# DLRM tower: single gather buffer, prologue transposes, and a software-pipelined tile loop across all five engines

A Trainium2 kernel in raw Bass, reviewed for correctness before it was run.

## The reference

~~~python
import numpy as np
import jax
import jax.numpy as jnp
def _softmax(x, axis=-1):
    return jax.nn.softmax(x, axis=axis)
def _gelu(x):
    return jax.nn.gelu(x, approximate=True)
def _silu(x):
    return jax.nn.silu(x)
def _sigmoid(x):
    return jax.nn.sigmoid(x)
def _layernorm(x, axis=-1, eps=1e-05):
    m = jnp.mean(x, axis=axis, keepdims=True)
    v = jnp.var(x, axis=axis, keepdims=True)
    return (x - m) / jnp.sqrt(v + eps)
def _scatter_add(tgt, idx, src, axis=0):
    return tgt.at[idx].add(src)
def _segment_sum(src, seg, n):
    return jax.ops.segment_sum(src, seg, n)
kernel_name = 'mk_dlrm_tower_d1_rec_r8_51092c'
def setup_inputs(seed: int=0):
    np.random.seed(seed)
    _w = jnp.asarray
    def _rec_inputs():
        import jax
        import jax.numpy as jnp
        _tk = jax.random.key(seed)
        ids = jnp.stack([jax.random.randint(jax.random.fold_in(_tk, 200 + f), (512,), 0, v, jnp.int32) for f, v in enumerate([12500, 1000, 12500, 1250, 125000, 1000, 1250, 1000, 12500, 1250, 1250, 1250, 1000, 1250, 12500, 1000, 12500, 12500, 1250, 12500, 1000, 1000, 1000, 1000, 1250, 12500])], axis=1)
        tbl_0 = 0.05 * jax.random.normal(jax.random.fold_in(_tk, 500 + 0), (12500, 128), jnp.float32)
        tbl_1 = 0.05 * jax.random.normal(jax.random.fold_in(_tk, 500 + 1), (1000, 128), jnp.float32)
        tbl_2 = 0.05 * jax.random.normal(jax.random.fold_in(_tk, 500 + 2), (12500, 128), jnp.float32)
        tbl_3 = 0.05 * jax.random.normal(jax.random.fold_in(_tk, 500 + 3), (1250, 128), jnp.float32)
        tbl_4 = 0.05 * jax.random.normal(jax.random.fold_in(_tk, 500 + 4), (125000, 128), jnp.float32)
        tbl_5 = 0.05 * jax.random.normal(jax.random.fold_in(_tk, 500 + 5), (1000, 128), jnp.float32)
        tbl_6 = 0.05 * jax.random.normal(jax.random.fold_in(_tk, 500 + 6), (1250, 128), jnp.float32)
        tbl_7 = 0.05 * jax.random.normal(jax.random.fold_in(_tk, 500 + 7), (1000, 128), jnp.float32)
        tbl_8 = 0.05 * jax.random.normal(jax.random.fold_in(_tk, 500 + 8), (12500, 128), jnp.float32)
        tbl_9 = 0.05 * jax.random.normal(jax.random.fold_in(_tk, 500 + 9), (1250, 128), jnp.float32)
        tbl_10 = 0.05 * jax.random.normal(jax.random.fold_in(_tk, 500 + 10), (1250, 128), jnp.float32)
        tbl_11 = 0.05 * jax.random.normal(jax.random.fold_in(_tk, 500 + 11), (1250, 128), jnp.float32)
        tbl_12 = 0.05 * jax.random.normal(jax.random.fold_in(_tk, 500 + 12), (1000, 128), jnp.float32)
        tbl_13 = 0.05 * jax.random.normal(jax.random.fold_in(_tk, 500 + 13), (1250, 128), jnp.float32)
        tbl_14 = 0.05 * jax.random.normal(jax.random.fold_in(_tk, 500 + 14), (12500, 128), jnp.float32)
        tbl_15 = 0.05 * jax.random.normal(jax.random.fold_in(_tk, 500 + 15), (1000, 128), jnp.float32)
        tbl_16 = 0.05 * jax.random.normal(jax.random.fold_in(_tk, 500 + 16), (12500, 128), jnp.float32)
        tbl_17 = 0.05 * jax.random.normal(jax.random.fold_in(_tk, 500 + 17), (12500, 128), jnp.float32)
        tbl_18 = 0.05 * jax.random.normal(jax.random.fold_in(_tk, 500 + 18), (1250, 128), jnp.float32)
        tbl_19 = 0.05 * jax.random.normal(jax.random.fold_in(_tk, 500 + 19), (12500, 128), jnp.float32)
        tbl_20 = 0.05 * jax.random.normal(jax.random.fold_in(_tk, 500 + 20), (1000, 128), jnp.float32)
        tbl_21 = 0.05 * jax.random.normal(jax.random.fold_in(_tk, 500 + 21), (1000, 128), jnp.float32)
        tbl_22 = 0.05 * jax.random.normal(jax.random.fold_in(_tk, 500 + 22), (1000, 128), jnp.float32)
        tbl_23 = 0.05 * jax.random.normal(jax.random.fold_in(_tk, 500 + 23), (1000, 128), jnp.float32)
        tbl_24 = 0.05 * jax.random.normal(jax.random.fold_in(_tk, 500 + 24), (1250, 128), jnp.float32)
        tbl_25 = 0.05 * jax.random.normal(jax.random.fold_in(_tk, 500 + 25), (12500, 128), jnp.float32)
        _rk = jax.random.fold_in(_tk, 7)
        r_dense_features = -0.000292821 + 1.00034 * jax.random.normal(jax.random.fold_in(_rk, 101), (512, 128), jnp.float32)
        W_top1 = 0.0405887 * jax.random.normal(jax.random.fold_in(_tk, 801), (607, 512), jnp.float32)
        W_top2 = 0.0441942 * jax.random.normal(jax.random.fold_in(_tk, 802), (512, 256), jnp.float32)
        W_top3 = 0.0625 * jax.random.normal(jax.random.fold_in(_tk, 803), (256, 1), jnp.float32)
        b_top1 = jnp.zeros((512,), jnp.float32)
        b_top2 = jnp.zeros((256,), jnp.float32)
        return (r_dense_features, ids, tbl_0, tbl_1, tbl_2, tbl_3, tbl_4, tbl_5, tbl_6, tbl_7, tbl_8, tbl_9, tbl_10, tbl_11, tbl_12, tbl_13, tbl_14, tbl_15, tbl_16, tbl_17, tbl_18, tbl_19, tbl_20, tbl_21, tbl_22, tbl_23, tbl_24, tbl_25, W_top1, b_top1, W_top2, b_top2, W_top3)
    r_dense_features, ids, tbl_0, tbl_1, tbl_2, tbl_3, tbl_4, tbl_5, tbl_6, tbl_7, tbl_8, tbl_9, tbl_10, tbl_11, tbl_12, tbl_13, tbl_14, tbl_15, tbl_16, tbl_17, tbl_18, tbl_19, tbl_20, tbl_21, tbl_22, tbl_23, tbl_24, tbl_25, W_top1, b_top1, W_top2, b_top2, W_top3 = _rec_inputs()
    def _L0_rec_setup():
        import jax, jax.numpy as jnp
        import numpy as np
        F = 26
        _TRIU_I, _TRIU_J = np.triu_indices(F + 1, k=1)
        key = jax.random.key(seed)
        k1, k2 = jax.random.split(key)
        B, D = (4096, 128)
        dense_features = jax.random.normal(k1, (B, D), dtype=jnp.float32)
        sparse_features = jax.random.normal(k2, (B, F, D), dtype=jnp.float32)
        return {'dense_features': dense_features, 'sparse_features': sparse_features}
    _L0_rec_all = _L0_rec_setup()
    _L0_rec_in = {k: v for k, v in _L0_rec_all.items() if k in ()}
    del _L0_rec_all
    return {'r_dense_features': r_dense_features, 'ids': ids, 'tbl_0': tbl_0, 'tbl_1': tbl_1, 'tbl_2': tbl_2, 'tbl_3': tbl_3, 'tbl_4': tbl_4, 'tbl_5': tbl_5, 'tbl_6': tbl_6, 'tbl_7': tbl_7, 'tbl_8': tbl_8, 'tbl_9': tbl_9, 'tbl_10': tbl_10, 'tbl_11': tbl_11, 'tbl_12': tbl_12, 'tbl_13': tbl_13, 'tbl_14': tbl_14, 'tbl_15': tbl_15, 'tbl_16': tbl_16, 'tbl_17': tbl_17, 'tbl_18': tbl_18, 'tbl_19': tbl_19, 'tbl_20': tbl_20, 'tbl_21': tbl_21, 'tbl_22': tbl_22, 'tbl_23': tbl_23, 'tbl_24': tbl_24, 'tbl_25': tbl_25, 'W_top1': W_top1, 'b_top1': b_top1, 'W_top2': W_top2, 'b_top2': b_top2, 'W_top3': W_top3}
def reference(r_dense_features, ids, tbl_0, tbl_1, tbl_2, tbl_3, tbl_4, tbl_5, tbl_6, tbl_7, tbl_8, tbl_9, tbl_10, tbl_11, tbl_12, tbl_13, tbl_14, tbl_15, tbl_16, tbl_17, tbl_18, tbl_19, tbl_20, tbl_21, tbl_22, tbl_23, tbl_24, tbl_25, W_top1, b_top1, W_top2, b_top2, W_top3):
    import jax
    import jax.numpy as jnp
    def _L0_rec_ref(dense_features, sparse_features):
        import jax, jax.numpy as jnp
        import numpy as np
        F = 26
        _TRIU_I, _TRIU_J = np.triu_indices(F + 1, k=1)
        combined = jnp.concatenate([dense_features[:, None, :], sparse_features], axis=1)
        interactions = jnp.einsum('bfd,bgd->bfg', combined, combined)
        interactions_flat = interactions[:, _TRIU_I, _TRIU_J]
        return jnp.concatenate([dense_features, interactions_flat], axis=1)
    e = jnp.stack([tbl_0[ids[:, 0]], tbl_1[ids[:, 1]], tbl_2[ids[:, 2]], tbl_3[ids[:, 3]], tbl_4[ids[:, 4]], tbl_5[ids[:, 5]], tbl_6[ids[:, 6]], tbl_7[ids[:, 7]], tbl_8[ids[:, 8]], tbl_9[ids[:, 9]], tbl_10[ids[:, 10]], tbl_11[ids[:, 11]], tbl_12[ids[:, 12]], tbl_13[ids[:, 13]], tbl_14[ids[:, 14]], tbl_15[ids[:, 15]], tbl_16[ids[:, 16]], tbl_17[ids[:, 17]], tbl_18[ids[:, 18]], tbl_19[ids[:, 19]], tbl_20[ids[:, 20]], tbl_21[ids[:, 21]], tbl_22[ids[:, 22]], tbl_23[ids[:, 23]], tbl_24[ids[:, 24]], tbl_25[ids[:, 25]]], axis=1)
    z = _L0_rec_ref(r_dense_features, e)
    z = z.reshape(z.shape[0], -1)
    h = jnp.concatenate([z, r_dense_features], axis=1)
    h = jnp.maximum(h @ W_top1 + b_top1, 0.0)
    h = jnp.maximum(h @ W_top2 + b_top2, 0.0)
    y = h @ W_top3
    return y
_drawn_inputs = setup_inputs
def setup_inputs(seed=0):
    import zlib
    import numpy as np
    out = dict(_drawn_inputs(seed))
    spreads = {'b_top1': (0.0, 0.1), 'b_top2': (0.0, 0.1)}
    factors = {}
    for name, (base, spread) in spreads.items():
        noise = np.random.default_rng([zlib.crc32(name.encode()), seed]).standard_normal(out[name].shape)
        drawn = base * np.exp(spread * noise) if base else spread * noise
        out[name] = jnp.asarray(drawn.astype(out[name].dtype))
    for name, factor in factors.items():
        out[name] = (out[name] * factor).astype(out[name].dtype)
    return out
~~~

## The kernel before

This version passed the check below.

~~~python
from contextlib import ExitStack
import concourse.bass as bass
from concourse import mybir
P = 128
NT = 26
F = NT + 1
FP = 32
D = 128
TB = 128
H1, H2 = 512, 256
N1, N2 = H1 // P, H2 // P
SEL = [1, 5, 7, 12, 15, 20]
NS = len(SEL)
GAT = [f for f in range(NT) if f not in SEL]
RP, RC = 125, 8
ACT_ROWS = 2
SLOTS = [1 + f for f in SEL] + [0] + [1 + f for f in GAT]
Q = 4
GC = Q * NT
M = -(-NT // Q)
GK = 2
GU = 4
GS = GK * GU * Q
NR = TB // GS
TG = 4
NX = 1 + len(GAT)
NG = 6
GROUPS = [(x, min(TG, NX - 1 - x)) for x in range(0, NX - 1, TG)] + [(NX - 1, 1)]
assert len(GROUPS) == NG and NG % 2 == 0 and NR % 2 == 0
ALU = mybir.AluOpType
ACT = mybir.ActivationFunctionType
F32 = mybir.dt.float32
F32R = mybir.dt.float32r
I32 = mybir.dt.int32
U32 = mybir.dt.uint32
def dlrm_tower(nc, dense, ids, picks, tables, w_dense, w_pairs, w2, w3, b1, b2, out):
    B = dense.shape[0]
    T = B // TB
    with ExitStack() as ctx:
        def sb(name, shape, dt=F32):
            return ctx.enter_context(nc.sbuf_tensor(name, shape, dt))
        def ps(name, shape):
            return ctx.enter_context(nc.psum_tensor(name, shape, F32))
        def sem(name):
            return ctx.enter_context(nc.semaphore(name))
        picks_sb = [sb(f"picks{n}_sb", [P, B], I32) for n in range(NS)]
        table = [sb(f"table{n}", [RP, RC, D]) for n in range(NS)]
        t_hi = [sb(f"t_hi{n}", [RP, RC, D], F32R) for n in range(2)]
        t_lo = [sb(f"t_lo{n}", [RP, RC, D], F32R) for n in range(2)]
        onehot = [sb(f"onehot{n}", [RP, RC, B], F32R) for n in range(2)]
        away = [sb(f"away{n}", [RP, ACT_ROWS, B]) for n in range(2)]
        rows_i = sb("rows_i", [P, RC], I32)
        rows = sb("rows", [P, RC])
        rows_neg = sb("rows_neg", [P, RC])
        picked = sb("picked", [P, NS, B])
        ids_sb = [sb(f"ids_sb{i}", [P, NT], I32) for i in range(2)]
        X = [sb(f"X{i}", [P, NX, D]) for i in range(2)]
        XT = sb("XT", [P, TB, FP])
        denseT = sb("denseT", [P, TB])
        Z = sb("Z", [P, M, TB])
        h1 = sb("h1", [P, N1, TB])
        h2 = sb("h2", [P, N2, TB])
        y = sb("y", [1, B])
        w_dense_sb = sb("w_dense_sb", [P, 2, H1])
        wd = sb("wd", [P, H1])
        w_pairs_sb = sb("w_pairs_sb", [P, M, H1])
        w2_sb = sb("w2_sb", [P, N1, H2])
        w3_sb = sb("w3_sb", [P, N2])
        b1_sb = sb("b1_sb", [P, N1])
        b2_sb = sb("b2_sb", [P, N2])
        ident = sb("ident", [P, P])
        pT = [ps(f"pT{k}", [P, TG, TB]) for k in range(2)]
        pG = [ps(f"pG{s}", [P, GK, 512]) for s in range(2)]
        p1 = [ps("p1_first", [P, N1 - 1, TB]), ps("p1_last", [P, 1, TB])]
        p2 = [pG[0][:, n, 0:TB] for n in range(N2)]
        pY = pG[1][0:1, 0, 0:TB]
        ids_in = [sem(f"ids_in{i}") for i in range(2)]
        dense_in = [sem(f"dense_in{i}") for i in range(2)]
        gathered = [[sem(f"gathered{i}_{g}") for g in range(NG)] for i in range(2)]
        picks_in = [sem(f"picks_in{n}") for n in range(NS)]
        table_in = [sem(f"table_in{n}") for n in range(NS)]
        wd_in = sem("wd_in")
        w1_in = sem("w1_in")
        rest_in = sem("rest_in")
        zeroed = sem("zeroed")
        ident_ready = sem("ident_ready")
        rows_made = sem("rows_made")
        rows_ready = sem("rows_ready")
        pads_ready = sem("pads_ready")
        wd_ready = sem("wd_ready")
        hi_ready = sem("hi_ready")
        away_ready = sem("away_ready")
        onehot_dve = sem("onehot_dve")
        onehot_act = sem("onehot_act")
        lo_ready = sem("lo_ready")
        picked_done = sem("picked_done")
        picked_ready = sem("picked_ready")
        xt_picked = sem("xt_picked")
        transposed = [sem(f"transposed{k}") for k in range(2)]
        xt_copied = [sem(f"xt_copied{k}") for k in range(2)]
        x_read = [sem(f"x_read{i}") for i in range(2)]
        gram_done = [sem(f"gram_done{s}") for s in range(2)]
        z_dve = [sem(f"z_dve{s}") for s in range(2)]
        z_act = [sem(f"z_act{s}") for s in range(2)]
        l1_done = [sem("l1_first_done"), sem("l1_last_done")]
        h1_ready = [sem("h1_first_ready"), sem("h1_last_ready")]
        l2_done = [sem(f"l2_done{n}") for n in range(N2)]
        h2_ready = [sem(f"h2_ready{n}") for n in range(N2)]
        l3_done = sem("l3_done")
        y_ready = sem("y_ready")
        stored = sem("stored")
        def copy_granule(copy, r, samples):
            for j in samples:
                src = pG[r % 2][32 * j:32 * j + 32, :, 0:GU * GC].rearrange("p k (u c) -> p k u c", c=GC)
                dst = Z[:, :, r * GS:(r + 1) * GS].rearrange("p m (k u j) -> p k u m j", k=GK, j=Q)
                for q in range(Q):
                    c = len(range(q, NT, Q))
                    last = copy(dst[32 * q:32 * q + 32, :, :, 0:c, j], src[:, :, :, j * NT + q:(j + 1) * NT:Q])
            return last
        def copy_group(copy, g):
            x, n = GROUPS[g]
            return copy(XT[:, :, NS + x:NS + x + n].rearrange("p b f -> p f b"), pT[g % 2][:, 0:n, :])
        block = ctx.enter_context(nc.Block())
        @block.sync
        def _(sp):
            def load_tile(par, t):
                sp.dma_start(ids_sb[par][:], ids[bass.ds(t * TB, TB), :]).then_inc(ids_in[par], 16)
                sp.dma_start(X[par][:, 0, :], dense[bass.ds(t * TB, TB), :]).then_inc(dense_in[par], 16)
            sp.dma_start(ids_sb[0][:], ids[0:TB, :]).then_inc(ids_in[0], 16)
            for n in range(NS):
                sp.dma_start(picks_sb[n][:], picks[n, :].partition_broadcast(P)).then_inc(picks_in[n], 16)
                sp.dma_start(table[n][:], tables[SEL[n]].rearrange("(p c) d -> p c d", c=RC)) \
                    .then_inc(table_in[n], 16)
                if n == 1:
                    sp.dma_start(X[0][:, 0, :], dense[0:TB, :]).then_inc(dense_in[0], 16)
            load_tile(1, 1)
            sp.dma_start(w_dense_sb[:], w_dense).then_inc(wd_in, 16)
            sp.dma_start(w_pairs_sb[:], w_pairs).then_inc(w1_in, 16)
            sp.dma_start(w2_sb[:], w2).then_inc(rest_in, 16)
            sp.dma_start(w3_sb[:], w3).then_inc(rest_in, 16)
            sp.dma_start(b1_sb[:], b1).then_inc(rest_in, 16)
            sp.dma_start(b2_sb[:], b2).then_inc(rest_in, 16)
            with sp.Fori(1, T // 2) as i:
                for par in range(2):
                    sp.wait_ge(x_read[par], i)
                    load_tile(par, 2 * i + par)
            sp.wait_ge(y_ready, T + 1)
            sp.dma_start(out.rearrange("b o -> o b"), y[:]).then_inc(stored, 16)
            sp.wait_ge(stored, 16)
        @block.gpsimd
        def _(pool):
            pool.iota(rows_i[:], [[1, RC]], base=0, channel_multiplier=RC).then_inc(rows_made, 1)
            pool.memset(ident[:], 0.0).then_inc(zeroed, 1)
            pool.wait_ge(zeroed, 1)
            pool.affine_select(out=ident[:], in_=ident[:], compare_op=ALU.not_equal, fill=1.0, base=0,
                               pattern=[[-1, P]], channel_multiplier=1).then_inc(ident_ready, 1)
            for t in range(T):
                par = t % 2
                if t >= 2:
                    pool.wait_ge(x_read[par], t // 2)
                pool.wait_ge(ids_in[par], 16 * (t // 2 + 1))
                for g, (x0, n) in enumerate(GROUPS):
                    for x in range(max(x0, 1), x0 + n):
                        f = GAT[x - 1]
                        at = ids_sb[par][:, f:f + 1].bitcast(U32)
                        pool.indirect_dma_start(X[par][:, x, :], None, tables[f], bass.IndirectOffsetOnAxis(at, 0)) \
                            .then_inc(gathered[par][g], 16)
        @block.vector
        def _(dve):
            dve.sem_inc(xt_copied[0], 1)
            dve.sem_inc(h1_ready[0], 1)
            for s in range(2):
                dve.sem_inc(z_dve[s], 1)
            dve.wait_ge(rows_made, 1)
            dve.tensor_copy(rows[:], rows_i[:]).then_inc(rows_ready, 1)
            dve.wait_ge(rows_ready, 1)
            dve.tensor_scalar(rows_neg[:], rows[:], -1.0, None, ALU.mult).then_inc(rows_ready, 1)
            dve.memset(XT[:, :, F:FP], 0.0).then_inc(pads_ready, 1)
            dve.memset(Z[:, M - 1, :], 0.0).then_inc(pads_ready, 1)
            for n in range(NS):
                dve.wait_ge(picks_in[n], 16)
                if n >= 2:
                    dve.wait_ge(picked_done, n - 1)
                for c in range(ACT_ROWS, RC):
                    last = dve.tensor_scalar(onehot[n % 2][:, c, :], picks_sb[n][0:RP, :], rows[0:RP, c:c + 1], None,
                                             ALU.is_equal)
                last.then_inc(onehot_dve, 1)
                dve.wait_ge(hi_ready, n + 1)
                dve.tensor_tensor(t_lo[n % 2][:], table[n][:], t_hi[n % 2][:].bitcast(F32),
                                  ALU.subtract).then_inc(lo_ready, 1)
            dve.wait_ge(pads_ready, 2)
            dve.wait_ge(wd_in, 16)
            dve.tensor_tensor(wd[:], w_dense_sb[:, 0, :], w_dense_sb[:, 1, :], ALU.add).then_inc(wd_ready, 1)
            with dve.Fori(0, T // 2) as i:
                for par in range(2):
                    t = 2 * i + par
                    for g in range(0, NG, 2):
                        dve.wait_ge(transposed[0], NG // 2 * t + g // 2 + 1)
                        if g == 0:
                            dve.tensor_copy(denseT[:], pT[0][:, 0, :])
                        copy_group(dve.tensor_copy, g).then_inc(xt_copied[0], 1)
                    for r in range(NR):
                        dve.wait_ge(gram_done[r % 2], NR // 2 * t + r // 2 + 1)
                        copy_granule(dve.tensor_copy, r, (0, 1)).then_inc(z_dve[r % 2], 1)
                    dve.wait_ge(l1_done[0], t + 1)
                    for n in range(N1 - 1):
                        last = dve.tensor_scalar(h1[:, n, :], p1[0][:, n, :], b1_sb[:, n:n + 1], 0.0, ALU.add, ALU.max)
                    last.then_inc(h1_ready[0], 1)
                    dve.wait_ge(l2_done[1], t + 1)
                    dve.tensor_scalar(h2[:, 1, :], p2[1], b2_sb[:, 1:2], 0.0, ALU.add, ALU.max) \
                        .then_inc(h2_ready[1], 1)
        @block.scalar
        def _(act):
            for free in (xt_copied[1], *z_act, h1_ready[1], y_ready):
                act.sem_inc(free, 1)
            act.wait_ge(rows_ready, 2)
            for n in range(NS):
                act.wait_ge(picks_in[n], 16)
                if n >= 2:
                    act.wait_ge(onehot_act, n - 1)
                for c in range(ACT_ROWS):
                    last = act.activation(away[n % 2][:, c, :], picks_sb[n][0:RP, :], ACT.Abs, bias=rows_neg[0:RP, c:c + 1])
                last.then_inc(away_ready, 1)
                act.wait_ge(table_in[n], 16)
                if n >= 2:
                    act.wait_ge(picked_done, n - 1)
                act.copy(t_hi[n % 2][:], table[n][:]).then_inc(hi_ready, 1)
                act.wait_ge(away_ready, n + 1)
                act.activation(onehot[n % 2][:, 0:ACT_ROWS, :], away[n % 2][:], ACT.Relu, bias=1.0, scale=-1.0) \
                    .then_inc(onehot_act, 1)
                if n >= 1:
                    act.wait_ge(picked_done, n)
                    act.copy(picked[:, n - 1, :], pG[(n - 1) % 2][:, 0, :]).then_inc(picked_ready, 1)
            act.wait_ge(picked_done, NS)
            act.copy(picked[:, NS - 1, :], pG[(NS - 1) % 2][:, 0, :]).then_inc(picked_ready, 1)
            act.wait_ge(picked_ready, NS)
            act.wait_ge(pads_ready, 2)
            act.wait_ge(rest_in, 64)
            with act.Fori(0, T // 2) as i:
                for par in range(2):
                    t = 2 * i + par
                    act.copy(XT[:, :, 0:NS].rearrange("p b f -> p f b"), picked[:, :, bass.ds(t * TB, TB)]) \
                        .then_inc(xt_picked, 1)
                    for g in range(1, NG, 2):
                        act.wait_ge(transposed[1], NG // 2 * t + g // 2 + 1)
                        copy_group(act.copy, g).then_inc(xt_copied[1], 1)
                    for r in range(NR):
                        act.wait_ge(gram_done[r % 2], NR // 2 * t + r // 2 + 1)
                        copy_granule(act.copy, r, (2, 3)).then_inc(z_act[r % 2], 1)
                    act.wait_ge(l1_done[1], t + 1)
                    act.activation(h1[:, N1 - 1, :], p1[1][:, 0, :], ACT.Relu, bias=b1_sb[:, N1 - 1:N1]) \
                        .then_inc(h1_ready[1], 1)
                    act.wait_ge(l2_done[0], t + 1)
                    act.activation(h2[:, 0, :], p2[0], ACT.Relu, bias=b2_sb[:, 0:1]).then_inc(h2_ready[0], 1)
                    act.wait_ge(l3_done, t + 1)
                    act.copy(y[:, bass.ds(t * TB, TB)], pY).then_inc(y_ready, 1)
        @block.tensor
        def _(pe):
            for n in range(NS):
                pe.wait_ge(onehot_act, n + 1)
                pe.wait_ge(onehot_dve, n + 1)
                pe.wait_ge(lo_ready, n + 1)
                if n >= 2:
                    pe.wait_ge(picked_ready, n - 1)
                for c in range(RC):
                    pe.matmul(pG[n % 2][:, 0, :], t_hi[n % 2][:, c, :], onehot[n % 2][:, c, :],
                              start=(c == 0), stop=False)
                    last = pe.matmul(pG[n % 2][:, 0, :], t_lo[n % 2][:, c, :], onehot[n % 2][:, c, :],
                                     start=False, stop=(c == RC - 1))
                last.then_inc(picked_done, 1)
            pe.wait_ge(picked_ready, NS)
            pe.wait_ge(ident_ready, 1)
            pe.wait_ge(pads_ready, 2)
            pe.wait_ge(wd_ready, 1)
            pe.wait_ge(w1_in, 16)
            pe.wait_ge(rest_in, 64)
            with pe.Fori(0, T // 2) as i:
                for par in range(2):
                    t = 2 * i + par
                    pe.wait_ge(dense_in[par], 16 * (i + 1))
                    for g, (x, n) in enumerate(GROUPS):
                        pe.wait_ge(gathered[par][g], 16 * (n - (x == 0)) * (i + 1))
                        pe.wait_ge(xt_copied[g % 2], NG // 2 * t + g // 2 + 1)
                        for f in range(n):
                            last = pe.transpose(pT[g % 2][:, f, :], X[par][:, x + f, :], ident[:])
                        last.then_inc(transposed[g % 2], 1)
                    for k in range(2):
                        pe.wait_ge(xt_copied[k], NG // 2 * (t + 1) + 1)
                    pe.wait_ge(xt_picked, t + 1)
                    for r in range(NR):
                        s = r % 2
                        pe.wait_ge(z_dve[s], NR // 2 * t + r // 2 + 1)
                        pe.wait_ge(z_act[s], NR // 2 * t + r // 2 + 1)
                        if r == 1:
                            pe.wait_ge(y_ready, t + 1)
                        for u in range(GK * GU):
                            b = r * GS + u * Q
                            last = pe.matmul(pG[s][:, u // GU, u % GU * GC:(u % GU + 1) * GC],
                                             XT[:, b:b + Q, :].rearrange("p b f -> p (b f)"),
                                             XT[:, b:b + Q, 1:F], start=True, stop=True)
                            if r == 0 and u == 0:
                                last.then_inc(x_read[par], 1)
                        last.then_inc(gram_done[s], 1)
                    for k in range(2):
                        pe.wait_ge(h1_ready[k], t + 1)
                    for n in range(N1):
                        pe.matmul(p1[n // (N1 - 1)][:, n % (N1 - 1), :], wd[:, n * P:(n + 1) * P], denseT[:],
                                  start=(n in (0, N1 - 1)), stop=False, skip_group_check=True)
                    for s in range(2):
                        pe.wait_ge(z_dve[s], NR // 2 * (t + 1) + 1)
                        pe.wait_ge(z_act[s], NR // 2 * (t + 1) + 1)
                    for n in range(N1):
                        for m in range(M):
                            last = pe.matmul(p1[n // (N1 - 1)][:, n % (N1 - 1), :],
                                             w_pairs_sb[:, m, n * P:(n + 1) * P], Z[:, m, :],
                                             start=False, stop=(m == M - 1), skip_group_check=True)
                        if n >= N1 - 2:
                            last.then_inc(l1_done[n - (N1 - 2)], 1)
                    pe.wait_ge(h1_ready[0], t + 2)
                    for m in range(N1):
                        if m == N1 - 1:
                            pe.wait_ge(h1_ready[1], t + 2)
                        for n in range(N2):
                            last = pe.matmul(p2[n], w2_sb[:, m, n * P:(n + 1) * P], h1[:, m, :],
                                             start=(m == 0), stop=(m == N1 - 1))
                            if m == N1 - 1:
                                last.then_inc(l2_done[n], 1)
                    for n in range(N2):
                        pe.wait_ge(h2_ready[n], t + 1)
                        last = pe.matmul(pY, w3_sb[:, n:n + 1], h2[:, n, :], start=(n == 0), stop=(n == N2 - 1))
                    last.then_inc(l3_done, 1)
def kernel(**inputs):
    import numpy as np
    import concourse.bacc as bacc
    from concourse.bass_utils import run_bass_kernel_spmd
    ids = np.asarray(inputs["ids"])
    w1 = np.asarray(inputs["W_top1"])
    B = ids.shape[0]
    none = w1.shape[0]
    row = np.full((P, M), none)
    for g in range(1, F):
        for f in range(g):
            m, q = divmod(g - 1, Q)
            a, b = sorted((SLOTS[f], SLOTS[g]))
            row[32 * q + f, m] = D + a * (2 * F - a - 1) // 2 + b - a - 1
    padded = np.concatenate([w1, np.zeros((1, H1), w1.dtype)])
    arrays = {
        "dense": np.asarray(inputs["r_dense_features"]),
        "ids": ids,
        "picks": ids[:, SEL].T,
        "w_dense": np.stack([w1[0:D], w1[none - D:none]], axis=1),
        "w_pairs": padded[row],
        "w2": np.asarray(inputs["W_top2"]).reshape(N1, P, H2).transpose(1, 0, 2),
        "w3": np.asarray(inputs["W_top3"]).reshape(N2, P).T,
        "b1": np.asarray(inputs["b_top1"]).reshape(N1, P).T,
        "b2": np.asarray(inputs["b_top2"]).reshape(N2, P).T,
    }
    for f in range(NT):
        arrays[f"tbl_{f}"] = np.asarray(inputs[f"tbl_{f}"])
    arrays = {f"in_{k}": np.ascontiguousarray(a) for k, a in arrays.items()}
    nc = bacc.Bacc("TRN2", target_bir_lowering=False, num_devices=1)
    ap = {k[3:]: nc.dram_tensor(k, a.shape, mybir.dt.from_np(a.dtype), kind="ExternalInput").ap()
          for k, a in arrays.items()}
    out = nc.dram_tensor("out_y", (B, 1), F32, kind="ExternalOutput").ap()
    dlrm_tower(nc, ap["dense"], ap["ids"], ap["picks"], [ap[f"tbl_{f}"] for f in range(NT)], ap["w_dense"],
               ap["w_pairs"], ap["w2"], ap["w3"], ap["b1"], ap["b2"], out)
    return run_bass_kernel_spmd(nc, [arrays], core_ids=[0]).results[0]["out_y"]
~~~

## The change

The change overlaps work on adjacent batch tiles. Tile 0's transposes are spread over the last three one-hot lookups. In the steady loop the first two transpose groups of tile t+1 run between the Gram matmuls and the pair matmuls of tile t, and the other four run after the upper layers. All ids are loaded once, and `X` shrinks to one buffer whose column groups are refilled as soon as `transposed` shows they were read. The dense half of layer one moves ahead of the Gram stage so that `denseT` is free early, and the last tile is peeled off as an epilogue.

~~~diff
--- before.py
+++ after.py
@@ -24,9 +24,11 @@
 NR = TB // GS
 TG = 4
 NX = 1 + len(GAT)
 NG = 6
+EARLY = 2
 GROUPS = [(x, min(TG, NX - 1 - x)) for x in range(0, NX - 1, TG)] + [(NX - 1, 1)]
+FIRST = [[]] * (NS - 3) + [[0, 1], [2, 3], [4, 5]]
 assert len(GROUPS) == NG and NG % 2 == 0 and NR % 2 == 0
 ALU = mybir.AluOpType
 ACT = mybir.ActivationFunctionType
 F32 = mybir.dt.float32
@@ -52,10 +54,10 @@
         rows_i = sb("rows_i", [P, RC], I32)
         rows = sb("rows", [P, RC])
         rows_neg = sb("rows_neg", [P, RC])
         picked = sb("picked", [P, NS, B])
-        ids_sb = [sb(f"ids_sb{i}", [P, NT], I32) for i in range(2)]
-        X = [sb(f"X{i}", [P, NX, D]) for i in range(2)]
+        ids_sb = sb("ids_sb", [P, T, NT], I32)
+        X = sb("X", [P, NX, D])
         XT = sb("XT", [P, TB, FP])
         denseT = sb("denseT", [P, TB])
         Z = sb("Z", [P, M, TB])
         h1 = sb("h1", [P, N1, TB])
@@ -73,11 +75,11 @@
         pG = [ps(f"pG{s}", [P, GK, 512]) for s in range(2)]
         p1 = [ps("p1_first", [P, N1 - 1, TB]), ps("p1_last", [P, 1, TB])]
         p2 = [pG[0][:, n, 0:TB] for n in range(N2)]
         pY = pG[1][0:1, 0, 0:TB]
-        ids_in = [sem(f"ids_in{i}") for i in range(2)]
-        dense_in = [sem(f"dense_in{i}") for i in range(2)]
-        gathered = [[sem(f"gathered{i}_{g}") for g in range(NG)] for i in range(2)]
+        ids_in = sem("ids_in")
+        dense_in = sem("dense_in")
+        gathered = [sem(f"gathered{g}") for g in range(NG)]
         picks_in = [sem(f"picks_in{n}") for n in range(NS)]
         table_in = [sem(f"table_in{n}") for n in range(NS)]
         wd_in = sem("wd_in")
         w1_in = sem("w1_in")
@@ -97,9 +99,8 @@
         picked_ready = sem("picked_ready")
         xt_picked = sem("xt_picked")
         transposed = [sem(f"transposed{k}") for k in range(2)]
         xt_copied = [sem(f"xt_copied{k}") for k in range(2)]
-        x_read = [sem(f"x_read{i}") for i in range(2)]
         gram_done = [sem(f"gram_done{s}") for s in range(2)]
         z_dve = [sem(f"z_dve{s}") for s in range(2)]
         z_act = [sem(f"z_act{s}") for s in range(2)]
         l1_done = [sem("l1_first_done"), sem("l1_last_done")]
@@ -122,29 +123,24 @@
             return copy(XT[:, :, NS + x:NS + x + n].rearrange("p b f -> p f b"), pT[g % 2][:, 0:n, :])
         block = ctx.enter_context(nc.Block())
         @block.sync
         def _(sp):
-            def load_tile(par, t):
-                sp.dma_start(ids_sb[par][:], ids[bass.ds(t * TB, TB), :]).then_inc(ids_in[par], 16)
-                sp.dma_start(X[par][:, 0, :], dense[bass.ds(t * TB, TB), :]).then_inc(dense_in[par], 16)
-            sp.dma_start(ids_sb[0][:], ids[0:TB, :]).then_inc(ids_in[0], 16)
+            sp.dma_start(ids_sb[:], ids.rearrange("(t p) f -> p t f", p=TB)).then_inc(ids_in, 16)
             for n in range(NS):
                 sp.dma_start(picks_sb[n][:], picks[n, :].partition_broadcast(P)).then_inc(picks_in[n], 16)
                 sp.dma_start(table[n][:], tables[SEL[n]].rearrange("(p c) d -> p c d", c=RC)) \
                     .then_inc(table_in[n], 16)
                 if n == 1:
-                    sp.dma_start(X[0][:, 0, :], dense[0:TB, :]).then_inc(dense_in[0], 16)
-            load_tile(1, 1)
+                    sp.dma_start(X[:, 0, :], dense[0:TB, :]).then_inc(dense_in, 16)
             sp.dma_start(w_dense_sb[:], w_dense).then_inc(wd_in, 16)
             sp.dma_start(w_pairs_sb[:], w_pairs).then_inc(w1_in, 16)
             sp.dma_start(w2_sb[:], w2).then_inc(rest_in, 16)
             sp.dma_start(w3_sb[:], w3).then_inc(rest_in, 16)
             sp.dma_start(b1_sb[:], b1).then_inc(rest_in, 16)
             sp.dma_start(b2_sb[:], b2).then_inc(rest_in, 16)
-            with sp.Fori(1, T // 2) as i:
-                for par in range(2):
-                    sp.wait_ge(x_read[par], i)
-                    load_tile(par, 2 * i + par)
+            with sp.Fori(1, T) as t:
+                sp.wait_ge(transposed[0], NG // 2 * (t - 1) + 1)
+                sp.dma_start(X[:, 0, :], dense[bass.ds(t * TB, TB), :]).then_inc(dense_in, 16)
             sp.wait_ge(y_ready, T + 1)
             sp.dma_start(out.rearrange("b o -> o b"), y[:]).then_inc(stored, 16)
             sp.wait_ge(stored, 16)
         @block.gpsimd
@@ -153,19 +149,18 @@
             pool.memset(ident[:], 0.0).then_inc(zeroed, 1)
             pool.wait_ge(zeroed, 1)
             pool.affine_select(out=ident[:], in_=ident[:], compare_op=ALU.not_equal, fill=1.0, base=0,
                                pattern=[[-1, P]], channel_multiplier=1).then_inc(ident_ready, 1)
+            pool.wait_ge(ids_in, 16)
             for t in range(T):
-                par = t % 2
-                if t >= 2:
-                    pool.wait_ge(x_read[par], t // 2)
-                pool.wait_ge(ids_in[par], 16 * (t // 2 + 1))
                 for g, (x0, n) in enumerate(GROUPS):
+                    if t >= 1:
+                        pool.wait_ge(transposed[g % 2], NG // 2 * (t - 1) + g // 2 + 1)
                     for x in range(max(x0, 1), x0 + n):
                         f = GAT[x - 1]
-                        at = ids_sb[par][:, f:f + 1].bitcast(U32)
-                        pool.indirect_dma_start(X[par][:, x, :], None, tables[f], bass.IndirectOffsetOnAxis(at, 0)) \
-                            .then_inc(gathered[par][g], 16)
+                        at = ids_sb[:, t, f:f + 1].bitcast(U32)
+                        pool.indirect_dma_start(X[:, x, :], None, tables[f], bass.IndirectOffsetOnAxis(at, 0)) \
+                            .then_inc(gathered[g], 16)
         @block.vector
         def _(dve):
             dve.sem_inc(xt_copied[0], 1)
             dve.sem_inc(h1_ready[0], 1)
@@ -176,8 +171,26 @@
             dve.wait_ge(rows_ready, 1)
             dve.tensor_scalar(rows_neg[:], rows[:], -1.0, None, ALU.mult).then_inc(rows_ready, 1)
             dve.memset(XT[:, :, F:FP], 0.0).then_inc(pads_ready, 1)
             dve.memset(Z[:, M - 1, :], 0.0).then_inc(pads_ready, 1)
+            def copies(t, groups):
+                for g in groups:
+                    if g % 2 == 0:
+                        dve.wait_ge(transposed[0], NG // 2 * t + g // 2 + 1)
+                        if g == 0:
+                            dve.tensor_copy(denseT[:], pT[0][:, 0, :])
+                        copy_group(dve.tensor_copy, g).then_inc(xt_copied[0], 1)
+            def granules(t):
+                for r in range(NR):
+                    dve.wait_ge(gram_done[r % 2], NR // 2 * t + r // 2 + 1)
+                    copy_granule(dve.tensor_copy, r, (0, 1)).then_inc(z_dve[r % 2], 1)
+            def relus(t):
+                dve.wait_ge(l1_done[0], t + 1)
+                for n in range(N1 - 1):
+                    last = dve.tensor_scalar(h1[:, n, :], p1[0][:, n, :], b1_sb[:, n:n + 1], 0.0, ALU.add, ALU.max)
+                last.then_inc(h1_ready[0], 1)
+                dve.wait_ge(l2_done[1], t + 1)
+                dve.tensor_scalar(h2[:, 1, :], p2[1], b2_sb[:, 1:2], 0.0, ALU.add, ALU.max).then_inc(h2_ready[1], 1)
             for n in range(NS):
                 dve.wait_ge(picks_in[n], 16)
                 if n >= 2:
                     dve.wait_ge(picked_done, n - 1)
@@ -187,76 +200,137 @@
                 last.then_inc(onehot_dve, 1)
                 dve.wait_ge(hi_ready, n + 1)
                 dve.tensor_tensor(t_lo[n % 2][:], table[n][:], t_hi[n % 2][:].bitcast(F32),
                                   ALU.subtract).then_inc(lo_ready, 1)
+                copies(0, FIRST[n])
             dve.wait_ge(pads_ready, 2)
             dve.wait_ge(wd_in, 16)
             dve.tensor_tensor(wd[:], w_dense_sb[:, 0, :], w_dense_sb[:, 1, :], ALU.add).then_inc(wd_ready, 1)
-            with dve.Fori(0, T // 2) as i:
-                for par in range(2):
-                    t = 2 * i + par
-                    for g in range(0, NG, 2):
-                        dve.wait_ge(transposed[0], NG // 2 * t + g // 2 + 1)
-                        if g == 0:
-                            dve.tensor_copy(denseT[:], pT[0][:, 0, :])
-                        copy_group(dve.tensor_copy, g).then_inc(xt_copied[0], 1)
-                    for r in range(NR):
-                        dve.wait_ge(gram_done[r % 2], NR // 2 * t + r // 2 + 1)
-                        copy_granule(dve.tensor_copy, r, (0, 1)).then_inc(z_dve[r % 2], 1)
-                    dve.wait_ge(l1_done[0], t + 1)
-                    for n in range(N1 - 1):
-                        last = dve.tensor_scalar(h1[:, n, :], p1[0][:, n, :], b1_sb[:, n:n + 1], 0.0, ALU.add, ALU.max)
-                    last.then_inc(h1_ready[0], 1)
-                    dve.wait_ge(l2_done[1], t + 1)
-                    dve.tensor_scalar(h2[:, 1, :], p2[1], b2_sb[:, 1:2], 0.0, ALU.add, ALU.max) \
-                        .then_inc(h2_ready[1], 1)
+            with dve.Fori(0, T - 1) as t:
+                granules(t)
+                copies(t + 1, range(EARLY))
+                relus(t)
+                copies(t + 1, range(EARLY, NG))
+            granules(T - 1)
+            relus(T - 1)
         @block.scalar
         def _(act):
             for free in (xt_copied[1], *z_act, h1_ready[1], y_ready):
                 act.sem_inc(free, 1)
             act.wait_ge(rows_ready, 2)
+            def copies(t, groups):
+                for g in groups:
+                    if g % 2 == 1:
+                        act.wait_ge(transposed[1], NG // 2 * t + g // 2 + 1)
+                        copy_group(act.copy, g).then_inc(xt_copied[1], 1)
+            def copy_picked(t):
+                act.copy(XT[:, :, 0:NS].rearrange("p b f -> p f b"), picked[:, :, bass.ds(t * TB, TB)]) \
+                    .then_inc(xt_picked, 1)
+            def granules(t):
+                for r in range(NR):
+                    act.wait_ge(gram_done[r % 2], NR // 2 * t + r // 2 + 1)
+                    copy_granule(act.copy, r, (2, 3)).then_inc(z_act[r % 2], 1)
+            def relus(t):
+                act.wait_ge(l1_done[1], t + 1)
+                act.activation(h1[:, N1 - 1, :], p1[1][:, 0, :], ACT.Relu, bias=b1_sb[:, N1 - 1:N1]) \
+                    .then_inc(h1_ready[1], 1)
+                act.wait_ge(l2_done[0], t + 1)
+                act.activation(h2[:, 0, :], p2[0], ACT.Relu, bias=b2_sb[:, 0:1]).then_inc(h2_ready[0], 1)
+                act.wait_ge(l3_done, t + 1)
+                act.copy(y[:, bass.ds(t * TB, TB)], pY).then_inc(y_ready, 1)
             for n in range(NS):
+                act.wait_ge(table_in[n], 16)
+                if n >= 2:
+                    act.wait_ge(picked_done, n - 1)
+                act.copy(t_hi[n % 2][:], table[n][:]).then_inc(hi_ready, 1)
                 act.wait_ge(picks_in[n], 16)
                 if n >= 2:
                     act.wait_ge(onehot_act, n - 1)
                 for c in range(ACT_ROWS):
-                    last = act.activation(away[n % 2][:, c, :], picks_sb[n][0:RP, :], ACT.Abs, bias=rows_neg[0:RP, c:c + 1])
+                    last = act.activation(away[n % 2][:, c, :], picks_sb[n][0:RP, :], ACT.Abs,
+                                          bias=rows_neg[0:RP, c:c + 1])
                 last.then_inc(away_ready, 1)
-                act.wait_ge(table_in[n], 16)
-                if n >= 2:
-                    act.wait_ge(picked_done, n - 1)
-                act.copy(t_hi[n % 2][:], table[n][:]).then_inc(hi_ready, 1)
                 act.wait_ge(away_ready, n + 1)
                 act.activation(onehot[n % 2][:, 0:ACT_ROWS, :], away[n % 2][:], ACT.Relu, bias=1.0, scale=-1.0) \
                     .then_inc(onehot_act, 1)
                 if n >= 1:
                     act.wait_ge(picked_done, n)
                     act.copy(picked[:, n - 1, :], pG[(n - 1) % 2][:, 0, :]).then_inc(picked_ready, 1)
+                copies(0, FIRST[n])
             act.wait_ge(picked_done, NS)
             act.copy(picked[:, NS - 1, :], pG[(NS - 1) % 2][:, 0, :]).then_inc(picked_ready, 1)
             act.wait_ge(picked_ready, NS)
             act.wait_ge(pads_ready, 2)
             act.wait_ge(rest_in, 64)
-            with act.Fori(0, T // 2) as i:
-                for par in range(2):
-                    t = 2 * i + par
-                    act.copy(XT[:, :, 0:NS].rearrange("p b f -> p f b"), picked[:, :, bass.ds(t * TB, TB)]) \
-                        .then_inc(xt_picked, 1)
-                    for g in range(1, NG, 2):
-                        act.wait_ge(transposed[1], NG // 2 * t + g // 2 + 1)
-                        copy_group(act.copy, g).then_inc(xt_copied[1], 1)
-                    for r in range(NR):
-                        act.wait_ge(gram_done[r % 2], NR // 2 * t + r // 2 + 1)
-                        copy_granule(act.copy, r, (2, 3)).then_inc(z_act[r % 2], 1)
-                    act.wait_ge(l1_done[1], t + 1)
-                    act.activation(h1[:, N1 - 1, :], p1[1][:, 0, :], ACT.Relu, bias=b1_sb[:, N1 - 1:N1]) \
-                        .then_inc(h1_ready[1], 1)
-                    act.wait_ge(l2_done[0], t + 1)
-                    act.activation(h2[:, 0, :], p2[0], ACT.Relu, bias=b2_sb[:, 0:1]).then_inc(h2_ready[0], 1)
-                    act.wait_ge(l3_done, t + 1)
-                    act.copy(y[:, bass.ds(t * TB, TB)], pY).then_inc(y_ready, 1)
+            copy_picked(0)
+            with act.Fori(0, T - 1) as t:
+                granules(t)
+                copies(t + 1, range(EARLY))
+                copy_picked(t + 1)
+                relus(t)
+                copies(t + 1, range(EARLY, NG))
+            granules(T - 1)
+            relus(T - 1)
         @block.tensor
         def _(pe):
+            def transposes(t, groups):
+                for g in groups:
+                    x, n = GROUPS[g]
+                    if g == 0:
+                        pe.wait_ge(dense_in, 16 * (t + 1))
+                    pe.wait_ge(gathered[g], 16 * (n - (x == 0)) * (t + 1))
+                    pe.wait_ge(xt_copied[g % 2], NG // 2 * t + g // 2 + 1)
+                    for f in range(n):
+                        last = pe.transpose(pT[g % 2][:, f, :], X[:, x + f, :], ident[:])
+                    last.then_inc(transposed[g % 2], 1)
+            def dense_part(t):
+                for k in range(2):
+                    pe.wait_ge(h1_ready[k], t + 1)
+                for n in range(N1):
+                    pe.matmul(p1[n // (N1 - 1)][:, n % (N1 - 1), :], wd[:, n * P:(n + 1) * P], denseT[:],
+                              start=(n in (0, N1 - 1)), stop=False, skip_group_check=True)
+            def gram(t):
+                for k in range(2):
+                    pe.wait_ge(xt_copied[k], NG // 2 * (t + 1) + 1)
+                pe.wait_ge(xt_picked, t + 1)
+                for r in range(NR):
+                    s = r % 2
+                    pe.wait_ge(z_dve[s], NR // 2 * t + r // 2 + 1)
+                    pe.wait_ge(z_act[s], NR // 2 * t + r // 2 + 1)
+                    if r == 1:
+                        pe.wait_ge(y_ready, t + 1)
+                    for u in range(GK * GU):
+                        b = r * GS + u * Q
+                        last = pe.matmul(pG[s][:, u // GU, u % GU * GC:(u % GU + 1) * GC],
+                                         XT[:, b:b + Q, :].rearrange("p b f -> p (b f)"),
+                                         XT[:, b:b + Q, 1:F], start=True, stop=True)
+                    last.then_inc(gram_done[s], 1)
+            def pairs_part(t):
+                for s in range(2):
+                    pe.wait_ge(z_dve[s], NR // 2 * (t + 1) + 1)
+                    pe.wait_ge(z_act[s], NR // 2 * (t + 1) + 1)
+                for n in range(N1):
+                    for m in range(M):
+                        last = pe.matmul(p1[n // (N1 - 1)][:, n % (N1 - 1), :],
+                                         w_pairs_sb[:, m, n * P:(n + 1) * P], Z[:, m, :],
+                                         start=False, stop=(m == M - 1), skip_group_check=True)
+                    if n >= N1 - 2:
+                        last.then_inc(l1_done[n - (N1 - 2)], 1)
+            def upper_layers(t):
+                pe.wait_ge(h1_ready[0], t + 2)
+                for m in range(N1):
+                    if m == N1 - 1:
+                        pe.wait_ge(h1_ready[1], t + 2)
+                    for n in range(N2):
+                        last = pe.matmul(p2[n], w2_sb[:, m, n * P:(n + 1) * P], h1[:, m, :],
+                                         start=(m == 0), stop=(m == N1 - 1))
+                        if m == N1 - 1:
+                            last.then_inc(l2_done[n], 1)
+                for n in range(N2):
+                    pe.wait_ge(h2_ready[n], t + 1)
+                    last = pe.matmul(pY, w3_sb[:, n:n + 1], h2[:, n, :], start=(n == 0), stop=(n == N2 - 1))
+                last.then_inc(l3_done, 1)
+            pe.wait_ge(ident_ready, 1)
             for n in range(NS):
                 pe.wait_ge(onehot_act, n + 1)
                 pe.wait_ge(onehot_dve, n + 1)
                 pe.wait_ge(lo_ready, n + 1)
@@ -267,69 +341,25 @@
                               start=(c == 0), stop=False)
                     last = pe.matmul(pG[n % 2][:, 0, :], t_lo[n % 2][:, c, :], onehot[n % 2][:, c, :],
                                      start=False, stop=(c == RC - 1))
                 last.then_inc(picked_done, 1)
+                transposes(0, FIRST[n])
             pe.wait_ge(picked_ready, NS)
-            pe.wait_ge(ident_ready, 1)
             pe.wait_ge(pads_ready, 2)
             pe.wait_ge(wd_ready, 1)
             pe.wait_ge(w1_in, 16)
             pe.wait_ge(rest_in, 64)
-            with pe.Fori(0, T // 2) as i:
-                for par in range(2):
-                    t = 2 * i + par
-                    pe.wait_ge(dense_in[par], 16 * (i + 1))
-                    for g, (x, n) in enumerate(GROUPS):
-                        pe.wait_ge(gathered[par][g], 16 * (n - (x == 0)) * (i + 1))
-                        pe.wait_ge(xt_copied[g % 2], NG // 2 * t + g // 2 + 1)
-                        for f in range(n):
-                            last = pe.transpose(pT[g % 2][:, f, :], X[par][:, x + f, :], ident[:])
-                        last.then_inc(transposed[g % 2], 1)
-                    for k in range(2):
-                        pe.wait_ge(xt_copied[k], NG // 2 * (t + 1) + 1)
-                    pe.wait_ge(xt_picked, t + 1)
-                    for r in range(NR):
-                        s = r % 2
-                        pe.wait_ge(z_dve[s], NR // 2 * t + r // 2 + 1)
-                        pe.wait_ge(z_act[s], NR // 2 * t + r // 2 + 1)
-                        if r == 1:
-                            pe.wait_ge(y_ready, t + 1)
-                        for u in range(GK * GU):
-                            b = r * GS + u * Q
-                            last = pe.matmul(pG[s][:, u // GU, u % GU * GC:(u % GU + 1) * GC],
-                                             XT[:, b:b + Q, :].rearrange("p b f -> p (b f)"),
-                                             XT[:, b:b + Q, 1:F], start=True, stop=True)
-                            if r == 0 and u == 0:
-                                last.then_inc(x_read[par], 1)
-                        last.then_inc(gram_done[s], 1)
-                    for k in range(2):
-                        pe.wait_ge(h1_ready[k], t + 1)
-                    for n in range(N1):
-                        pe.matmul(p1[n // (N1 - 1)][:, n % (N1 - 1), :], wd[:, n * P:(n + 1) * P], denseT[:],
-                                  start=(n in (0, N1 - 1)), stop=False, skip_group_check=True)
-                    for s in range(2):
-                        pe.wait_ge(z_dve[s], NR // 2 * (t + 1) + 1)
-                        pe.wait_ge(z_act[s], NR // 2 * (t + 1) + 1)
-                    for n in range(N1):
-                        for m in range(M):
-                            last = pe.matmul(p1[n // (N1 - 1)][:, n % (N1 - 1), :],
-                                             w_pairs_sb[:, m, n * P:(n + 1) * P], Z[:, m, :],
-                                             start=False, stop=(m == M - 1), skip_group_check=True)
-                        if n >= N1 - 2:
-                            last.then_inc(l1_done[n - (N1 - 2)], 1)
-                    pe.wait_ge(h1_ready[0], t + 2)
-                    for m in range(N1):
-                        if m == N1 - 1:
-                            pe.wait_ge(h1_ready[1], t + 2)
-                        for n in range(N2):
-                            last = pe.matmul(p2[n], w2_sb[:, m, n * P:(n + 1) * P], h1[:, m, :],
-                                             start=(m == 0), stop=(m == N1 - 1))
-                            if m == N1 - 1:
-                                last.then_inc(l2_done[n], 1)
-                    for n in range(N2):
-                        pe.wait_ge(h2_ready[n], t + 1)
-                        last = pe.matmul(pY, w3_sb[:, n:n + 1], h2[:, n, :], start=(n == 0), stop=(n == N2 - 1))
-                    last.then_inc(l3_done, 1)
+            with pe.Fori(0, T - 1) as t:
+                dense_part(t)
+                gram(t)
+                transposes(t + 1, range(EARLY))
+                pairs_part(t)
+                upper_layers(t)
+                transposes(t + 1, range(EARLY, NG))
+            dense_part(T - 1)
+            gram(T - 1)
+            pairs_part(T - 1)
+            upper_layers(T - 1)
 def kernel(**inputs):
     import numpy as np
     import concourse.bacc as bacc
     from concourse.bass_utils import run_bass_kernel_spmd
~~~

## The check

The check is the build for the chip, then a run in the instruction-level simulator with its race detector on. The run must end, and the outputs must be finite and agree with the reference within bounds. The ways it can end:

A. it passes
B. a data race: two accesses to the same memory (SBUF, PSUM or DRAM) that nothing orders, a PSUM bank conflict among them
C. a semaphore race: a wait that different increments can meet, or an increment or clear that is not ordered with a wait and can change what the wait sees
D. deadlock or hang: instructions wait on each other for ever, whether the build finds the cycle, the simulator stops, or the run times out
E. NaN or inf turns up in an output or on the way
F. wrong values: finite, but they differ from the reference by more than the check allows
G. a read of memory that was never written or still holds another tile's data, or an access out of bounds
H. the build refuses the kernel: no space, an operand or instruction that the hardware rules do not allow, or a check of the builder such as low-precision accumulation
I. the chip stops the program with an error

## The review, before the run

Constants: T=4, NG=6, NR=4. `GROUPS` has sizes 4,4,4,4,4,1.

**`denseT` (least trusted).** `dense_part(t)` waits only on `h1_ready`, with no adjacent wait for DVE's copy.
- RAW: PE has already run `transposes(t, ...)` through g=4. That waited for `xt_copied[0]` >= 3t+3, while group 0's copy brings it to 3t+2. The `denseT` copy precedes that copy on DVE. In the prologue, g=4 sits in `FIRST[5]`, before `dense_part(0)`.
- WAR: DVE overwrites `denseT` in `copies(t + 1, range(EARLY))`, after `granules(t)` saw both `gram_done` at 2t+2. PE issues `dense_part(t)` before `gram(t)`, so the read is finished.

**`X`, single buffer.** Group g of tile t-1 brings `transposed[g % 2]` to 3(t-1)+g//2+1, exactly the value Pool awaits before refilling group g. SP awaits 1, 4, 7 for column 0, which is group 0. PE is the only incrementer.

**DMA counts.** `gathered[g]` gains 48 (g=0), 64 (g=1..4) or 16 (g=5) per tile. PE waits for that times t+1. The next tile's gathers start only after PE passed the previous wait, so increments of two tiles cannot mix. `dense_in` has one DMA in flight at a time. `ids_sb` is written once and read after `pool.wait_ge(ids_in, 16)`.

**`XT`.** DVE and ACT both finish `granules(t)`, hence all four Gram rounds, before writing tile t+1. PE waits for `xt_copied[k]` >= 3(t+1)+1 and `xt_picked` >= t+1; `copy_picked(0)` supplies the first. The prologue writes columns 6..26, disjoint from the 27..31 pad memset, and PE still waits for `pads_ready`.

**`pT`.** Group g of tile t requires `xt_copied[g % 2]` >= 3t+g//2+1, which is the initial credit plus every earlier copy of that parity. The two banks alternate.

**`pG`, `p2`, `pY`.** `pairs_part` waits for `z_dve` and `z_act` >= 2(t+1)+1 before `p2` reuses `pG[0]`. `upper_layers` waits for both `h2_ready`, so the next Gram round 0 is clear. Round 1 waits for `y_ready` >= t+1. Lookup banks are released by `picked_ready` >= NS.

**`p1`.** The group now stays open across the Gram matmuls and two transpose groups, which write other banks. Their `start` flags cannot clear its written bits. `h1_ready` >= t+1 protects the earlier reads.

**`Z`, `h1`, `h2`.** `gram(t+1)` follows `pairs_part(t)` on PE, so granule copies cannot overtake reads of `Z`. `l1_done` and `l2_done` cover `h1` and `h2` likewise. The memset of the last `Z` row is awaited through `pads_ready` by DVE and ACT before any granule.

**Deadlock, prologue.** At n=3 PE needs `onehot_act`, `onehot_dve` and `lo_ready` at 4 and `picked_ready` at 2, all issued before either copier blocks on `transposed`. Groups 2 and 3 at n=4 need `xt_copied` = 2, supplied by n=3; groups 4 and 5 follow the same way. `ident_ready` is now awaited before the loop.

**Deadlock, loop.** PE, DVE and ACT agree on order: Gram, groups 0-1, layers, groups 2-5. The early transposes need only gathers and a dense load released by tile t's transposes, and `xt_copied` values that `gram(t)` has already awaited. ACT's `l3_done` wait comes before groups 3 and 5, and PE issues layer three before them.

**Lookup reorder on ACT.** `t_hi` and the later `onehot` write both follow `picked_done` >= n-1. `away` still waits for its own semaphore.

**Ends.** Three trips plus the epilogue give four tiles; `y_ready` reaches 5, as SP expects.

**Build.** SBUF use falls by about one 10.5 KiB `X`. PSUM is unchanged. The register expression `t - 1` is new in form but simple. `bass.ds` with a plain integer was already used.

**Numerics.** Operands and accumulation order within each output are unchanged.

Chances: A 92%, B 2.5%, C 1%, D 1.5%, E 0.3%, F 0.7%, G 0.5%, H 1.3%, I 0.2%.
Forecast: A.

## The result

The version passed the check.

## Why

The run shows only that this version passes. The orderings below come from the code, and every slip named here is not run.

**`denseT`, one buffer with its reader moved.** PE runs `dense_part(t)`, then `gram(t)`, then `transposes(t + 1, range(EARLY))`.
- DVE overwrites `denseT` inside `copies(t + 1, range(EARLY))`. That comes after `granules(t)` and after `dve.wait_ge(transposed[0], NG // 2 * t + g // 2 + 1)` for the new tile. Both signals come from PE instructions issued behind `dense_part(t)`.
- The copy carries no increment of its own. With the credit of 1, `xt_copied[0]` is 3t+2 after group 0 and 3t+3 after group 2. PE waited for 3t+3 before group 4, so two later DVE copies had finished.
- Had `dense_part(t)` been put behind the early transposes, DVE could replace `denseT` while PE still needed the old tile.

**`XT`, one buffer refilled inside the trip.** Both copiers finish `granules(t)`, which sees both `gram_done` semaphores at 2t+2, before they write tile t+1. With the early copies ahead of `granules(t)` in all three programs, they could overwrite columns the Gram matmuls still had to read.

**`X`, two buffers reduced to one.** Pool's `pool.wait_ge(transposed[g % 2], NG // 2 * (t - 1) + g // 2 + 1)` is exactly the value that group g of tile t-1 produces. A value one lower would admit the gather while the transposes could still be reading. SP waits for 1, 4 and 7 before reloading column 0.

**`gathered[g]`, one set for all tiles.** PE waits for 48, 64 or 16 times t+1. The next tile's gathers into group g start only after PE's transposes of that group, which stand behind this wait. Increments of two tiles therefore cannot fill one wait.

**`p1`, held open longer.** Gram rounds and two transpose groups now run between the starting matmuls and `pairs_part`. They write `pG` and `pT`. The sizes are 2+2 KiB for `pT` and 4+4 KiB for `pG`, each a whole number of 2 KiB banks; the printed code does not show where they are placed. `p1_first` and `p1_last` were evidently in different banks already: in one shared bank, the `start` at n=3 would have cleared the first three outputs' bits, and the earlier version passed.

**Blocking order.** After the dense half, PE in a loop trip issues Gram, groups 0 and 1, pair matmuls, upper layers, groups 2 to 5. DVE and ACT wait in the same order. In the prologue each `FIRST[n]` group follows lookup n on all three engines. At n=3 PE's `picked_ready` wait is for 2, which ACT posts before it waits on `transposed`. ACT's `l3_done` wait would hang if it stood behind group 3's copy while PE issued that group only after a `y_ready` wait for the same tile's output; here PE's next `y_ready` wait is in the next `gram`.

**Counts.** Three trips and the epilogue cover tiles 0 to 3. `y_ready` reaches 1+4=5, which is SP's `T + 1`.

The evidence does not settle whether the new order is faster. It also shows no run with any single wait removed, so it does not say which waits are redundant.

## On a chip

No chip run is shown. The Trainium skill's page "VectorE: DVE Perf Modes" reports same-engine stale reads on silicon where no semaphore stands between two Vector instructions; the `denseT` copy has no increment of its own, but by the code its reader is PE, behind a semaphore on a later Vector copy. Whether the overlap gains time on a chip is open, since nothing shown measures it.

## The review in hindsight

The forecast was right. The deciding step was to take each buffer that had become single or moved and put a number on the wait that guards it. Examples are "exactly the value Pool awaits before refilling group g" for `X`, and the pair 3t+2 and 3t+3 for `denseT`. Comparing the blocking order of PE, DVE and ACT, prologue included, then closed the deadlock question.

One step was thinner than the rest. For `p1` the review says the intervening matmuls "write other banks" without counting banks. This mattered, because in the earlier version no other matmul or transpose stood between the dense matmuls and the pair matmuls. The declared sizes of `pT` and `pG` would have supported the claim in a line. The conclusion holds all the same.

## What to carry to other kernels

When a loop is pipelined across tiles, take every single-buffered tensor and find the wait that proves its last reader has finished, with the semaphore value written out including any initial credit. Where a compute instruction that produces a value has no increment of its own, check at least that the awaited value belongs to a later compute instruction or a drain of the same engine, or follows from a wait on one (a later nop's increment alone does not show completion); this does not carry over to DMAs, which do not complete in the order in which one engine issues them. When a PSUM group is held open longer, list what now runs inside it and check the banks: the Trainium skill's page "PSUM — Partial Sum Buffer" says that a starting matmul clears the written bits of its whole bank in the quadrants it writes. Last, lay the engines' blocking orders side by side, with prologue and epilogue.
